# A change to a kernel

A Trainium2 kernel in raw Bass. Each change is traced through the code before it is run; then its result is given, and at the end why.

## The inputs

From the reference program:

~~~python
kernel_name = 'mk_hybrid_d1_jaxref_r4_2a12a3'
~~~

The reference program's inputs, by name, type and shape:

~~~text
L0_attn_a_x: float32 [8, 1024, 256]
L0_attn_a_ln_w: float32 [256]
L0_attn_a_ln_b: float32 [256]
L0_attn_a_Wq: float32 [256, 128]
L0_attn_a_Wk: float32 [256, 128]
L0_attn_a_Wv: float32 [256, 256]
L0_attn_a_gk_w1: float32 [256, 16]
L0_attn_a_gk_w2: float32 [16, 128]
L0_attn_a_gk_b2: float32 [128]
L0_attn_a_Wg: float32 [256, 256]
L0_attn_a_rms_w: float32 [16]
L0_attn_a_Wo: float32 [256, 256]
L0_attn_a_W1: float32 [256, 512]
L0_attn_a_b1: float32 [512]
L0_attn_a_W2: float32 [512, 256]
L0_attn_a_b2: float32 [256]
L0_attn_b_A: float32 [16, 16]
L0_attn_b_B: float32 [256, 16]
L0_attn_b_C: float32 [16, 256]
L0_attn_b_W_out: float32 [256, 256]
L0_attn_b_b_out: float32 [256]
L0_ffn_router_w: float32 [8, 256]
L0_ffn_expert_weights: float32 [8, 256, 256]
~~~

## The kernel

This version passes the check below. Parts that the changes do not touch are left out, as marked.

~~~python
from contextlib import ExitStack
import concourse.bass as bass
import numpy as np
from concourse import mybir
F32 = mybir.dt.float32
F32R = mybir.dt.float32r
U32 = mybir.dt.uint32
ALU = mybir.AluOpType
ACT = mybir.ActivationFunctionType
AX = mybir.AxisListType
P = 128
B, T, D = 8, 1024, 256
TS = 32
ROUNDS = T // TS
TOK = B * TS
TILES = TOK // P
BQ = B // TILES
KC = D // P
HEADS, DK, DV = 16, 8, 16
HQ = 4
J = HEADS // HQ
# ... lines 22 to 28 left out
NB = 3 * N
# ... lines 30 to 38 left out
STAGES = 8
SKEW = STAGES - 1
PEELED = STAGES
BANK = {"Y0": 3, "Z": 2, "QK": 6, "VG0": 2, "VG1": 0, "KT": 6, "SD": 0, "O": 4, "OG": 7, "WO": 7, "Y1": 6, "F1A": 3,
    "F1B": 6, "F2": 6, "T1": 2, "L1": 1, "G1_0": 7, "G1_1": 2, "G1_2": 3, "G1_3": 1, "G1_4": 7, "G1_5": 6, "G1_6": 0,
    "G1_7": 7, "TR": 3, "RB": 5, "RO": 4, "T2": 0, "L2": 0, "G2_0": 2, "G2_1": 1, "G2_2": 7, "G2_3": 3, "G2_4": 2, "G2_5": 1,
    "G2_6": 0, "G2_7": 6}
# ... lines 46 to 62 left out
C_ID, C_CAUSAL, C_HEAD, C_BLOCK, C_IOTA, C_RESET = 0, 128, 160, 164, 228, 236
# ... lines 64 to 79 left out
def build(nc, x, wts, out):
    ctx = ExitStack()
    with ctx:
        def sb(name, shape, dt=F32):
            return ctx.enter_context(nc.sbuf_tensor(name, shape, dt))
        sems = {}
        def sem(name):
            if name not in sems:
                sems[name] = ctx.enter_context(nc.semaphore(name))
            return sems[name]
        cst = sb("cst", [P, C_END])
        ident = cst[:, C_ID:C_ID + P]
        causal = cst[:, C_CAUSAL:C_CAUSAL + TS]
        headmask = cst[:, C_HEAD:C_HEAD + HQ]
# ... lines 94 to 103 left out
        cT, woutT, cw = sb("cT", [P, KC, NB]), sb("woutT", [P, KC, D]), sb("cw", [P, D], F32R)
# ... lines 105 to 117 left out
        y0, nrm = sb("y0", [P, TILES, D]), sb("nrm", [P, 2, TILES])
        hTs = sb("hTs", [P, 2, KC, TOK], F32R)
        zb, ge, glog, gcum, grel = (sb(n, [P, TOK]) for n in ("zb", "ge", "glog", "gcum", "grel"))
# ... lines 121 to 134 stand in the diff
        og = sb("og", [P, TILES, D])
        oTs = sb("oTs", [P, 2, KC, TOK], F32R)
        xag, xhat, res, xmid, y1 = (sb(n, [P, TILES, D]) for n in ("xag", "xhat", "res", "xmid", "y1"))
        st_f, mv_f, rf = sb("st_f", [P, TILES, 6]), sb("mv_f", [P, TILES, 2]), sb("rf", [P, 3, TILES])
        h2Ts = sb("h2Ts", [P, 2, KC, TOK], F32R)
        gT, gTs = sb("gT", [P, FB, TOK]), sb("gTs", [P, 2, FB, TOK], F32R)
# ... lines 141 to 170 left out
        hs = sb("hs", [P, B, TS], F32R)
        h_lead = sb("h_lead", [NB, B], F32R)
        ps = ctx.enter_context(nc.psum_tensor("ps", [P, 8, 512], F32))
        SD = BANK["SD"]
# ... lines 175 to 179 left out
        def bt(ap):
            return ap.rearrange("p (b t) -> p b t", t=TS)
# ... lines 182 to 197 left out
        def live(it, stage):
            return not isinstance(it, int) or 0 <= it - stage < ROUNDS
# ... lines 200 to 202 left out
        def readers(it, use):
            found = {}
            for order in BANK_ORDER.values():
                uses = [u for u, _, _ in order]
                if use in uses:
                    k, at, back = uses.index(use), it, 0
                    while not isinstance(at, int) or at >= 0:
                        k, at, back = (k - 1, at, back) if k else (len(order) - 1, at - 1, back + 1)
                        _, stage_, reader = order[k]
                        if live(at, stage_):
                            name, count = done_by(reader, cnt(at, stage_))
                            age = (back + stage_, -reader[2] if isinstance(reader, tuple) else 0)
                            if name not in found or age < found[name][0]:
                                found[name] = age, count
                            break
            return [(name, count) for name, (_, count) in found.items()]
# ... lines 219 to 223 left out
        def past(count):
            return max(count, 0) if isinstance(count, int) else count
        def value(eng, count):
            return past(count) if isinstance(count, int) else eng.to_reg(count)
# ... lines 228 to 236 left out
        def _(sp):
            def load_x(dst, n, name):
                for i in range(TILES):
                    sp.dma_start(dst[:, i, :], x[i * BQ:(i + 1) * BQ, bass.ds(n * TS, TS), :]).then_inc(sem(name), 16)
            def store(n):
                for i in range(TILES):
                    sp.dma_start(out[i * BQ:(i + 1) * BQ, bass.ds(n * TS, TS), :], m2.acc[:, i, :]).then_inc(sem("stored"), 16)
            load_x(xin, 0, "x_loaded")
            for dst, src in early_sync:
                sp.dma_start(dst, src).then_inc(sem("early"), 16)
            sp.wait_ge(sem("pads_zero"), 1)
            sp.wait_ge(sem("early"), EARLY)
            for dst, src in late_sync:
                sp.dma_start(dst, src).then_inc(sem("late"), 16)
            for dst, src in recurrence_weights:
                sp.dma_start(dst, src).then_inc(sem("a_loaded"), 16)
            sp.wait_ge(sem("spread_zero"), 1)
            def spread_v():
# ... lines 255 to 264 stand in the diff
                    spread, last, written = value(sp, c2), value(sp, c2 - 1), value(sp, c2 * 16)
                    sp.wait_ge(sem("pads_zero"), 1)
                    sp.wait_ge(sem("O11"), last)
                    sp.wait_ge(sem("vt1"), spread)
                    sp.wait_ge(sem("vt0"), spread)
                    sp.dma_start(vrow.rearrange("(i q) s c -> (q s) i c", q=BQ), vtok[:]).then_inc(sem("v_out"), 16)
# ... lines 271 to 281 stand in the diff
                if live(it, 0) and not (isinstance(it, int) and it == 0):
                    sp.wait_ge(sem("y0"), past(c0 - 1))
                    load_x(xin, it, "x_loaded")
                if live(it, 2):
                    sp.wait_ge(sem("res"), past(c2 - 1))
                    load_x(xag, it - 2, "x_again")
                if live(it, 7):
                    sp.wait_ge(sem("acc2"), c7 * VECTOR_GROUPS * 2)
                    store(it - 7)
            rounds(sp, body)
            sp.wait_ge(sem("stored"), 16 * TILES * ROUNDS)
        @block.gpsimd
        def _(pool):
# ... lines 295 to 303 left out
            g.memset(hs[ROW_LEAD:P].bitcast(F32), 1.0).then_inc(sem("zeros"), 1)
            pool.wait_ge(sem("zeros"), 2)
            g.memset(state[:], 0.0).then_inc(sem("pads_zero"), 1)
            pool.wait_ge(sem("pads_zero"), 1)
            pool.wait_ge(sem("spread_zero"), 1)
            def rstd(mv, buf, name, count, shift=False):
                g.tensor_scalar(buf[:, 0, :], mv[:, :, 1], EPS, 1.0, ALU.add, ALU.mult).then_inc(sem(f"var_{name}"), 1)
                pool.wait_ge(sem(f"var_{name}"), count)
                g.tensor_tensor(buf[:, 1, :], buf[:, 0, :], mhalf[:, 0:TILES], ALU.pow).then_inc(sem(f"rstd_{name}"), 1)
                if shift:
                    pool.wait_ge(sem(f"rstd_{name}"), count)
                    g.tensor_tensor(buf[:, 0, :], buf[:, 1, :], mv[:, :, 0], ALU.mult).then_inc(sem(f"mr_{name}"), 1)
                    target = value(pool, count)
                    pool.wait_ge(sem("pads_zero"), 1)
                    pool.wait_ge(sem(f"mr_{name}"), target)
                    g.tensor_scalar(buf[:, 2, :], buf[:, 0, :], -1.0, 1.0, ALU.mult, ALU.mult).then_inc(sem(f"shift_{name}"), 1)
            def inner_rstd(count):
# ... lines 321 to 323 left out
                g.tensor_tensor(ra[:, 2, :], ra[:, 1, :], ra[:, 1, :], ALU.mult).then_inc(sem("inner_step"), 1)
                pool.wait_ge(sem("inner_step"), past((count - 1) * STEPS + 1))
                g.tensor_tensor(ra[:, 3, :], ra[:, 2, :], mv_a[:, :, 1], ALU.mult).then_inc(sem("inner_step"), 1)
                target = value(pool, (count - 1) * STEPS + 2)
                pool.wait_ge(sem("pads_zero"), 1)
                pool.wait_ge(sem("inner_step"), target)
                g.tensor_scalar(ra[:, 4, :], ra[:, 3, :], EPS, 1.0, ALU.add, ALU.mult).then_inc(sem("inner_step"), 1)
# ... lines 331 to 333 left out
                g.tensor_tensor(ra[:, 6, :], ra[:, 5, :], ra[:, 1, :], ALU.mult).then_inc(sem("rstd_inner"), 1)
# ... lines 335 to 338 left out
            def keep_norm(count):
# ... lines 340 to 342 left out
                g.tensor_tensor(nrm[:, 0, :], mv_a[:, :, 0], one[:, 0:TILES], ALU.mult).then_inc(sem("nrm"), 1)
            def body(it):
                c0, c1, c2, c3, c4, c5, c6, c7 = (cnt(it, k) for k in range(STAGES))
# ... lines 346 to 348 left out
                if live(it, 2):
                    target = value(pool, c2)
                    pool.wait_ge(sem("pads_zero"), 1)
                    pool.wait_ge(sem("oss"), target)
                    g.tensor_scalar(omean[:], oss[:], 1.0 / DV, EPS, ALU.mult, ALU.add).then_inc(sem("omean"), 1)
# ... lines 354 to 361 left out
                if live(it, 4):
                    target = value(pool, c4)
                    pool.wait_ge(sem("pads_zero"), 1)
# ... lines 365 to 369 left out
                if live(it, 2):
                    pool.wait_ge(sem("onorm"), c2)
                    g.tensor_tensor(og[:].rearrange("p i d -> p (i d)"), onorm[:].rearrange("p h v -> p (h v)"),
                                         sg[:].rearrange("p i d -> p (i d)"), ALU.mult).then_inc(sem("og"), 1)
                if live(it, 1):
                    pool.wait_ge(sem("emid"), c1)
                    pool.wait_ge(sem("elast"), past(c1 - 1))
                    pool.wait_ge(sem("smid"), past(c1 - 1))
                    g.tensor_tensor(dec[:], emid[:], elast[:], ALU.mult).then_inc(sem("dec"), 1)
                if live(it, 2):
                    pool.wait_ge(sem("smid"), c2)
                    pool.wait_ge(sem("dstate"), c2)
                    g.tensor_tensor(state[:], smid[:], dstate[:], ALU.add).then_inc(sem("state"), 1)
                if live(it, 3):
                    pool.wait_ge(sem("res"), c3)
                    g.tensor_tensor(res[:], res[:], xmid[:], ALU.add).then_inc(sem("res_mid"), 1)
                if live(it, 1):
                    pool.wait_ge(sem("dec"), c1)
                    g.tensor_tensor(elast[:], eq[:, :, TS - 1], one[:, 0:1].broadcast_to([P, B]), ALU.mult).then_inc(sem("elast"), 1)
                if live(it, 0):
                    target = value(pool, c0)
                    pool.wait_ge(sem("pads_zero"), 1)
                    pool.wait_ge(sem("mv_a"), target)
                    inner_rstd(c0)
# ... lines 394 to 400 stand in the diff
                    pool.wait_ge(sem("pads_zero"), 1)
                    pool.wait_ge(sem("mv_m2"), target)
                    rstd(m2.mv, m2.r, "m2", c5, True)
                if live(it, 3):
                    target = value(pool, c3)
                    pool.wait_ge(sem("pads_zero"), 1)
                    pool.wait_ge(sem("mv_m1"), target)
                    rstd(m1.mv, m1.r, "m1", c3, True)
                if live(it, 2):
                    pool.wait_ge(sem("x1"), past(c2 - 1))
                    g.tensor_tensor(res[:], xag[:], b2[:].unsqueeze(1).broadcast_to([P, TILES, D]), ALU.add).then_inc(sem("res"), 1)
                    target = value(pool, c2)
                    pool.wait_ge(sem("pads_zero"), 1)
                    pool.wait_ge(sem("mv_f"), target)
                    rstd(mv_f, rf, "f", c2)
                if live(it, 3):
                    pool.wait_ge(sem("scaled1"), past((c3 - 1) * TILES + 1))
# ... lines 418 to 420 left out
        def _(act):
# ... lines 422 to 428 left out
            a.activation(wz[:, 0], ps[:, 1, 0:D].rearrange("p (c n) -> p c n", c=KC), ACT.Copy).then_inc(sem("weights_lead"), 1)
            act.wait_ge(sem("early"), EARLY)
            a.activation(wa[:, 0, 0:W_O], raw(0, W_O), ACT.Copy).then_inc(sem("weights_lead"), 1)
            for dst, src in late_scalar:
                act.dma_start(dst, src).then_inc(sem("late"), 16)
            act.wait_ge(sem("pads_zero"), 1)
            def split_late():
# ... lines 436 to 441 left out
                a.activation(cw_lead, ps[0:NB, BANK["RB"], 0:D], ACT.Copy).then_inc(sem("weights_lead"), 1)
                act.wait_ge(sem("weights_rest"), REST["scaled_out"])
                a.activation(wa[:, 0, W_O:W_END], raw(W_O, W_END - W_O), ACT.Copy).then_inc(sem("weights_lead"), 1)
                a.activation(rws[:, :, 0, :], rw[:], ACT.Copy).then_inc(sem("weights_lead"), 1)
            def split_experts():
                act.wait_ge(sem("experts"), 16)
                a.activation(we[:, 0, :], stage[:], ACT.Copy).then_inc(sem("weights_lead"), 1)
            def state_of(k, count):
                act.wait_ge(sem("rnn_mm"), past((count - 1) * TS + k + 1))
                a.activation(h_lead[:], ps[0:NB, BANK["RB"], k * B:(k + 1) * B], ACT.Tanh)
                a.activation(h_whole, ps[0:NB, BANK["RB"], k * B:(k + 1) * B], ACT.Tanh).then_inc(sem("rnn_tanh"), 1)
# ... lines 453 to 456 left out
            def affine(bank, name):
                for c in range(KC):
                    ins = a.activation(ps[:, bank, c * TOK:(c + 1) * TOK], ps[:, bank, c * TOK:(c + 1) * TOK], ACT.Identity,
                                       bias=lnb[:, c:c + 1], scale=lnw[:, c:c + 1])
                ins.then_inc(sem(name), 1)
            def scaled(m, i, bank):
                a.activation(m.part[:, i, 0, :], ps[:, bank, 0:D], ACT.Identity, bias=m.bias[:, i:i + 1], scale=m.coef[:, i, 0:1])
                return a.activation(m.part[:, i, 1, :], ps[:, bank, D:2 * D], ACT.Identity, scale=m.coef[:, i, 1:2])
            def gate_and_values(i, bank, count):
# ... lines 466 to 471 stand in the diff
                a.activation(eq[:], bt(grel[:]), ACT.Exp, scale=1.0 / GATE_NORM)
                a.activation(ek[:], bt(grel[:]), ACT.Exp, scale=-1.0 / GATE_NORM)
                a.activation(emid[:], bt(gcum[:])[:, :, MID], ACT.Exp, scale=1.0 / GATE_NORM).then_inc(sem("emid"), 1)
            def body(it):
                c0, c1, c2, c3, c4, c5, c6, c7 = (cnt(it, k) for k in range(STAGES))
# ... lines 477 to 487 left out
                if live(it, 4):
                    act.wait_ge(sem("h2T"), c4)
                    a.activation(h2Ts[:, 0], by_chunk("Y1"), ACT.Copy).then_inc(sem("h2T0"), 1)
# ... lines 491 to 499 left out
                if live(it, 3):
                    act.wait_ge(sem("O11"), c3)
                    a.activation(osq[:], ps[:, BANK["O"], :].rearrange("p (h v) -> p h v", v=DV), ACT.Square).then_inc(sem("osq"), 1)
                if live(it, 6):
                    state_of(17, c6)
                if live(it, 2):
                    act.wait_ge(sem("Z"), c2)
                    a.activation(zb[:], ps[:, BANK["Z"], 0:TOK], ACT.Identity, bias=b2g[:, 0:1]).then_inc(sem("zb"), 1)
# ... lines 508 to 543 left out
                if live(it, 4):
                    act.wait_ge(sem("gT"), c4)
                    a.activation(gTs[:, 0], gT[:], ACT.Copy).then_inc(sem("gT0"), 1)
# ... lines 547 to 565 left out
                if live(it, 5):
                    act.wait_ge(sem("TR"), c5)
                    a.activation(yrT[:].rearrange("p c (t b) -> p c b t", b=B),
                                 by_chunk("TR").rearrange("p c (b t) -> p c b t", t=TS), ACT.Copy).then_inc(sem("yrT"), 1)
# ... lines 570 to 580 stand in the diff
                if live(it, 2):
                    act.wait_ge(sem("KT"), c2)
                    a.activation(ktok[:], ps[:, BANK["KT"], 0:TOK].rearrange("p (i c) -> p i c", c=P), ACT.Copy).then_inc(sem("ktok"), 1)
                    if isinstance(it, int) and it == 2:
# ... lines 585 to 590 stand in the diff
                if live(it, 5):
                    state_of(1, c5)
                    state_of(2, c5)
                    state_of(3, c5)
                    state_of(4, c5)
                if live(it, 6):
                    act.wait_ge(sem("shift_m2"), c6)
                    normed(m2.y, m2.x, m2.r).then_inc(sem("ym2"), 1)
                if live(it, 5):
                    state_of(5, c5)
                if live(it, 4):
                    act.wait_ge(sem("shift_m1"), c4)
                    normed(m1.y, m1.x, m1.r).then_inc(sem("ym1"), 1)
                if live(it, 5):
                    state_of(6, c5)
                if live(it, 1):
                    act.wait_ge(sem("Y0"), c1)
# ... lines 608 to 610 left out
                if live(it, 4):
                    act.wait_ge(sem("T1"), c4)
                    a.activation(m1.yT[:, 0], by_chunk("T1"), ACT.Copy).then_inc(sem("lead1"), 1)
                if live(it, 1):
                    act.wait_ge(sem("hT"), c1)
                    a.activation(hTs[:, 0], by_chunk("Y0"), ACT.Copy).then_inc(sem("hT0"), 1)
                if live(it, 5):
                    state_of(8, c5)
                    state_of(9, c5)
                    act.wait_ge(sem("x3"), past(c5 - 1))
                    act.wait_ge(sem("mv_r"), c5)
                    a.activation(x2b[:], m1.acc[:], ACT.Copy).then_inc(sem("x2b"), 1)
# ... lines 623 to 626 left out
                if live(it, 6):
                    act.wait_ge(sem("T2"), c6)
                    a.activation(m2.yT[:, 0], by_chunk("T2"), ACT.Copy).then_inc(sem("lead2"), 1)
            rounds(act, body)
# ... lines 631 to 637 stand in the diff
            def split_early():
                dve.wait_ge(sem("weights_lead"), LEAD["gate"])
                v.tensor_tensor(wz[:, 1], ps[:, 1, 0:D].rearrange("p (c n) -> p c n", c=KC), wz[:, 0].bitcast(F32), ALU.subtract).then_inc(sem("weights_rest"), 1)
                dve.wait_ge(sem("weights_lead"), LEAD["early"])
                v.tensor_tensor(wa[:, 1, 0:W_O], raw(0, W_O), wa[:, 0, 0:W_O].bitcast(F32), ALU.subtract).then_inc(sem("weights_rest"), 1)
            def scale_out():
                dve.wait_ge(sem("late"), LATE)
                v.tensor_scalar(raw(W_O, KC * D), raw(W_O, KC * D), rmsw[:], 0.5, ALU.mult, ALU.mult).then_inc(sem("weights_rest"), 1)
# ... lines 646 to 650 left out
            def split_recurrence():
                dve.wait_ge(sem("weights_lead"), LEAD["recurrence_out"])
                dve.wait_ge(sem("a_loaded"), A_LOADED)
                v.tensor_scalar(a_signed, a_lead.bitcast(F32), lead_sign, None, ALU.mult).then_inc(sem("signed"), 1)
                v.tensor_scalar(cw_signed, cw_lead.bitcast(F32), lead_sign, None, ALU.mult).then_inc(sem("signed"), 1)
# ... lines 656 to 658 left out
                v.scalar_tensor_tensor(cw[0:NB, :], ps[0:NB, BANK["RB"], 0:D], whole_sign, cw_signed, ALU.mult, ALU.add).then_inc(sem("weights_rest"), 1)
            def split_state(k, count):
                dve.wait_ge(sem("rnn_tanh"), past((count - 1) * TS + k + 1))
                if k == 0:
                    dve.wait_ge(sem("RO"), past(count - 1))
                v.scalar_tensor_tensor(hs[0:NB, :, k], h_whole, keeps_rest, h_lead[:].bitcast(F32), ALU.mult, ALU.subtract).then_inc(sem("rnn_h"), 1)
# ... lines 665 to 668 left out
            def stats(src, st, mv, name, count):
# ... lines 670 to 673 left out
                dve.wait_ge(sem("pads_zero"), 1)
# ... lines 675 to 682 left out
            def combine(m, k, bank, count):
                i, pr = k // PAIRS, k % PAIRS
                before = (count - 1) * VECTOR_GROUPS + i * (PAIRS - 1) + pr - 1
                for e in (2 * pr, 2 * pr + 1):
                    if e > 2:
                        dve.wait_ge(sem(f"acc{m.s}"), past(before * 2 + e % 2))
                    v.scalar_tensor_tensor(m.acc[:, i, :], ps[:, bank, e % 2 * D:(e % 2 + 1) * D], m.coef[:, i, e:e + 1],
                                                m.acc[:, i, :], ALU.mult, ALU.add).then_inc(sem(f"acc{m.s}"), 1)
            def route(m, bank, count):
                halves = ps[:, bank, 0:TILES * 2 * E].rearrange("p (i s e) -> p i s e", s=2, e=E)
                v.tensor_copy(m.half[:], halves[:, :, 0, :]).then_inc(sem(f"half{m.s}"), 1)
                dve.wait_ge(sem(f"half{m.s}"), count)
                v.tensor_tensor(m.lg[:], m.half[:], halves[:, :, 1, :], ALU.add).then_inc(sem(f"lg{m.s}"), 1)
                target = value(dve, count)
                dve.wait_ge(sem("pads_zero"), 1)
# ... lines 698 to 702 left out
                dve.wait_ge(sem("pads_zero"), 1)
# ... lines 704 to 708 left out
                v.tensor_tensor(m.sub[:, :, E:E + TOPK], m.mx[:, :, 0:TOPK], top.broadcast_to([P, TILES, TOPK]), ALU.subtract).then_inc(sem(f"sub{m.s}"), 1)
            def weigh(m, count):
# ... lines 711 to 716 left out
                v.scalar_tensor_tensor(m.dens[:, 1, :], m.dens[:, 0, :], TOPK_EPS, m.two[:], ALU.mult, ALU.add).then_inc(sem(f"weigh{m.s}"), 1)
# ... lines 718 to 720 left out
                v.tensor_tensor(m.pk[:], m.p[:, :, E:E + TOPK], m.invs[:, 0, :].unsqueeze(2).broadcast_to([P, TILES, TOPK]), ALU.mult)
                v.tensor_tensor(m.wk[:], m.p[:, :, E:E + TOPK], m.invs[:, 1, :].unsqueeze(2).broadcast_to([P, TILES, TOPK]), ALU.mult).then_inc(sem(f"weigh{m.s}"), 1)
                dve.wait_ge(sem(f"weigh{m.s}"), past(count * STEPS))
                v.tensor_tensor(m.pw[:], m.pk[:], m.wk[:], ALU.mult).then_inc(sem(f"pw{m.s}"), 1)
                for i in range(TILES):
                    for k in range(TOPK):
                        ins = v.tensor_scalar(m.oh[:, k, i, :], iota, m.ixf[:, i, k:k + 1], m.wk[:, i, k:k + 1], ALU.is_equal, ALU.mult)
                ins.then_inc(sem(f"oh{m.s}"), 1)
                dve.wait_ge(sem(f"pw{m.s}"), count)
# ... lines 730 to 735 stand in the diff
                c0, c1, c2, c3, c4, c5, c6, c7 = (cnt(it, k) for k in range(STAGES))
                if live(it, 6):
                    split_state(23, c6)
# ... lines 739 to 746 left out
                if live(it, 3):
                    dve.wait_ge(sem("orstd"), c3)
                    v.tensor_tensor(onorm[:], ps[:, BANK["O"], :].rearrange("p (h v) -> p h v", v=DV),
                                         orstd[:].unsqueeze(2).broadcast_to([P, TILES * HEADS, DV]), ALU.mult).then_inc(sem("onorm"), 1)
                if live(it, 6):
                    split_state(25, c6)
                if live(it, 1):
                    dve.wait_ge(sem("x_loaded"), c1 * 16 * TILES)
                    dve.wait_ge(sem("nrm"), past(c1 - 1))
                    stats(xin, st_a, mv_a, "a", c1)
                if live(it, 6):
                    split_state(26, c6)
# ... lines 759 to 765 stand in the diff
                if live(it, 7):
                    dve.wait_ge(sem("moe2"), past((c7 - 1) * GROUPS + 4))
                    combine(m2, 3, BANK["G2_3"], c7)
                if live(it, 6):
                    split_state(28, c6)
                if live(it, 2):
                    dve.wait_ge(sem("vt1"), c2)
                    dve.wait_ge(sem("og"), past(c2 - 1))
                    v.scalar_tensor_tensor(sg[:, 1, :], th[:, 1, :], 1.0, ps[:, BANK["VG1"], D:2 * D], ALU.add, ALU.mult).then_inc(sem("sg1"), 1)
# ... lines 775 to 790 left out
                if live(it, 2):
                    dve.wait_ge(sem("QK"), c2)
                    dve.wait_ge(sem("emid"), c2)
                    v.scalar_tensor_tensor(qt[:], ps[:, BANK["QK"], 0:TOK], QSCALE, eq[:].rearrange("p b t -> p (b t)"), ALU.mult, ALU.mult).then_inc(sem("qt"), 1)
                    dve.wait_ge(sem("vt0"), c2)
                    v.scalar_tensor_tensor(sg[:, 0, :], th[:, 0, :], 1.0, ps[:, BANK["VG0"], D:2 * D], ALU.add, ALU.mult).then_inc(sem("sg0"), 1)
                if live(it, 3):
                    dve.wait_ge(sem("oT_lead"), c3)
# ... lines 799 to 801 left out
                if live(it, 6):
                    dve.wait_ge(sem("RO"), c6)
                    dve.wait_ge(sem("x2b"), c6)
                    v.tensor_tensor(m2.x[:].rearrange("p i d -> p (i d)"), ps[:, BANK["RO"], :], x2b[:].rearrange("p i d -> p (i d)"), ALU.add).then_inc(sem("x3"), 1)
                if live(it, 5):
                    split_state(1, c5)
                if live(it, 6):
                    dve.wait_ge(sem("x3"), c6)
# ... lines 810 to 812 left out
                if live(it, 1):
                    dve.wait_ge(sem("rstd_inner"), c1)
# ... lines 815 to 824 left out
                    dve.wait_ge(sem("x1"), c4)
                    stats(m1.x, m1.st, m1.mv, "m1", c4)
                if live(it, 5):
# ... lines 828 to 839 stand in the diff
                                         blockmask.unsqueeze(1).unsqueeze(1).broadcast_to([P, TILES, BQ, HQ * DV]),
                                         ALU.mult).then_inc(sem("dstate"), 1)
                    if isinstance(it, int) and it == 2:
                        split_late()
                        split_recurrence()
                    if isinstance(it, int) and it == 3:
                        split_experts(0)
                        split_experts(1)
                if live(it, 3):
                    dve.wait_ge(sem("WO"), c3)
                    dve.wait_ge(sem("res_mid"), past(c3 - 1))
# ... lines 851 to 853 left out
                if live(it, 3):
                    dve.wait_ge(sem("xmid"), c3)
# ... lines 856 to 863 left out
                if live(it, 1):
                    dve.wait_ge(sem("hT0"), c1)
# ... lines 866 to 869 left out
                if live(it, 3):
                    dve.wait_ge(sem("rstd_f"), c3)
# ... lines 872 to 893 left out
                if live(it, 3):
                    dve.wait_ge(sem("h2T0"), c3)
# ... lines 896 to 957 left out
                if live(it, 1):
                    dve.wait_ge(sem("grel"), c1)
# ... lines 960 to 968 left out
        def _(pe):
# ... lines 970 to 974 left out
            pe.wait_ge(sem("pads_zero"), 1)
# ... lines 976 to 1000 left out
            def step(k, count):
                if k:
                    pe.wait_ge(sem("rnn_h"), past((count - 1) * TS + k))
                recur(k).then_inc(sem("rnn_mm"), 1)
            def logits(m, bank):
                for i in range(TILES):
                    for c in range(KC):
                        rows, o = slice(i * P, (i + 1) * P), i * 2 * E
                        t.matmul(ps[:, bank, o:o + 2 * E], m.yT[:, 0, c, rows], rws[:, c].rearrange("p s e -> p (s e)"),
                                 start=(c == 0), stop=False, skip_group_check=True)
                        ins = t.matmul(ps[:, bank, o:o + E], m.yT[:, 1, c, rows], rws[:, c, 0, :],
                                       start=False, stop=(c == KC - 1), skip_group_check=True)
                return ins
            def scores(i):
                for q in range(BQ):
# ... lines 1016 to 1023 stand in the diff
                    r = slice(q * 32, q * 32 + 32)
                    for j in range(J):
                        ins = t.matmul(ps[32 * j:32 * j + 32, SD + q, TOK + i * HQ * DV:TOK + (i + 1) * HQ * DV],
# ... lines 1027 to 1044 stand in the diff
                filling = isinstance(it, int) and it < PEELED - 1
                filled = isinstance(it, int) and it < PEELED
                if live(it, 2):
                    pe.wait_ge(sem("y0"), c2)
                    for name, count in readers(it, "Y0"):
                        pe.wait_ge(sem(name), count)
                    transposed(BANK["Y0"], y0).then_inc(sem("Y0"), 1)
                if live(it, 5):
                    pe.wait_ge(sem("ym1"), c5)
                    for name, count in readers(it, "T1"):
                        pe.wait_ge(sem(name), count)
                    transposed(BANK["T1"], m1.y).then_inc(sem("T1"), 1)
# ... lines 1057 to 1072 stand in the diff
                        pe.wait_ge(sem(name), count)
                    transposed(BANK["T2"], m2.y).then_inc(sem("T2"), 1)
                if live(it, 5):
                    pe.wait_ge(sem("yT1"), c5)
                    for name, count in readers(it, "L1"):
# ... lines 1078 to 1095 left out
                if live(it, 5):
                    for name, count in readers(it, "G1_1"):
# ... lines 1098 to 1101 left out
                if live(it, 5):
                    for name, count in readers(it, "G1_2"):
                        pe.wait_ge(sem(name), count)
# ... lines 1105 to 1112 stand in the diff
                    for name, count in readers(it, "G1_3"):
                        pe.wait_ge(sem(name), count)
                    moe(m1, 3, BANK["G1_3"]).then_inc(sem("moe1"), 1)
                if live(it, 6):
                    step(14, c6)
                if live(it, 5):
                    for name, count in readers(it, "G1_4"):
# ... lines 1120 to 1123 left out
                if live(it, 7):
                    pe.wait_ge(sem("yT2"), c7)
                    for name, count in readers(it, "L2"):
                        pe.wait_ge(sem(name), count)
                    logits(m2, BANK["L2"]).then_inc(sem("L2"), 1)
# ... lines 1129 to 1135 stand in the diff
                    pe.wait_ge(sem("hTs"), c2)
                    for name, count in readers(it, "Z"):
                        pe.wait_ge(sem(name), count)
                    product(ps[:, BANK["Z"], 0:TOK], lambda p, c: wz[:, p, c, :], lambda p, c: hTs[:, p, c, :], KC).then_inc(sem("Z"), 1)
                if live(it, 6):
                    step(17, c6)
                if live(it, 5):
                    for name, count in readers(it, "G1_5"):
# ... lines 1144 to 1232 left out
                if live(it, 3):
                    pe.wait_ge(sem("og"), c3)
# ... lines 1235 to 1258 left out
                if live(it, 2):
                    pe.wait_ge(sem("kt"), c2)
                    for name, count in readers(it, "KT"):
                        pe.wait_ge(sem(name), count)
                    for i in range(TILES):
                        ins = t.transpose(ps[:, BANK["KT"], i * P:(i + 1) * P], kt[:, i * P:(i + 1) * P], ident)
                    ins.then_inc(sem("KT"), 1)
                    if isinstance(it, int) and it == 2:
                        recurrence_out()
                if live(it, 6):
                    pe.wait_ge(sem("rnn_h"), c6 * TS)
                    for name, count in readers(it, "RO"):
# ... lines 1271 to 1286 stand in the diff
                    for name, count in readers(it, "F2"):
# ... lines 1288 to 1297 stand in the diff
                    ins = product(ps[:, BANK["F2"], 1 * D:2 * D], lambda p, f: gTs[:, p, f, 1 * P:2 * P],
                                  lambda p, f: wcols(W_2, p, f, D, 0, D), FB)
                    ins.then_inc(sem("F2"), 1)
                if live(it, 5):
                    step(3, c5)
                if live(it, 2):
                    target = value(pe, c2)
                    pe.wait_ge(sem("pads_zero"), 1)
# ... lines 1306 to 1316 left out
                if live(it, 2):
                    state_update(1).then_inc(sem("DS1"), 1)
# ... lines 1319 to 1362 left out
~~~

## The check

Each version is built for the chip and then run in the instruction-level simulator with its race detector on. The run must end, and the outputs must be finite and agree with the reference within bounds. A version can fail by a data race, a semaphore race, a deadlock, NaN or inf, wrong values, a read of memory that it has not written, or a refusal by the build. The simulator fills memory that was never written with NaN and refuses most reads of bytes that still belong to an earlier tile. The race detector takes semaphore waits and drains, with what follows from them, as order. Queue order serves between TensorE's matmuls and transposes, except in the row-tile case below; on another engine it does not order a compute instruction's write after an earlier compute instruction's read, whatever the distance. It also counts as data races, when nothing orders them, two engines on one PSUM bank and 32-partition quadrant, reads included; two matmuls from different row tiles of one tiling mode into one bank and quadrant; and two Pool instructions in which different Q7 cores both read or both write the same 16 partitions, the cores being counted from each operand's start partition. A wait on an engine's compute instruction covers its earlier compute instructions. Most reads of SBUF or PSUM bytes last written under another tensor's name are refused, padding included.

## Change 1, to the kernel above

~~~diff
--- before.py
+++ after.py
@@ -121,14 +121,14 @@
         eq, ek = sb("eq", [P, B, TS]), sb("ek", [P, B, TS])
         emid, elast, dec = sb("emid", [P, B]), sb("elast", [P, B]), sb("dec", [P, B])
         qt, kt = sb("qt", [P, TOK]), sb("kt", [P, TOK])
-        kx = sb("kx", [P, B, HQ, TS])
+        qx = sb("qx", [P, B, HQ, TS])
         ktok = sb("ktok", [P, TILES, P])
         vtok, th, sg = (sb(n, [P, TILES, D]) for n in ("vtok", "th", "sg"))
-        att = sb("att", [P, J, B, TS])
+        att, atx = sb("att", [P, TILES, HQ, J * TS]), sb("atx", [P, B, J * TS])
         vrow = nc.dram_tensor("vrow", (B, TS, D), F32, kind="Internal").ap()
+        arow = nc.dram_tensor("arow", (B, TS, HQ, J * TS), F32, kind="Internal").ap()
         vx = sb("vx", [P, B, HQ, J * DV])
         state, dstate = (sb(n, [P, B, HQ * DV]) for n in ("state", "dstate"))
-        sx = sb("sx", [P, B, D])
         osq, onorm = (sb(n, [P, TILES * HEADS, DV]) for n in ("osq", "onorm"))
         smid = sb("smid", [P, B, HQ * DV])
         oss, omean, orstd = (sb(n, [P, TILES * HEADS]) for n in ("oss", "omean", "orstd"))
@@ -255,10 +255,9 @@
                 for h in range(HQ):
                     cols = slice(h * J * DV, (h + 1) * J * DV)
                     sp.dma_start(vx[h * TS:(h + 1) * TS, :, h, :], vrow[:, :, cols].rearrange("b s c -> s b c")).then_inc(sem("v_spread"), 16)
-            def spread_state():
-                for j in range(J):
-                    r = slice(32 * j, 32 * j + 32)
-                    sp.dma_start(sx[r, :, j * HQ * DV:(j + 1) * HQ * DV], smid[r]).then_inc(sem("sx"), 16)
+            def spread_scores():
+                for h in range(HQ):
+                    sp.dma_start(atx[h * TS:(h + 1) * TS], arow[:, :, h, :].rearrange("b s c -> s b c")).then_inc(sem("att_spread"), 16)
             def body(it):
                 c0, c2, c7 = (cnt(it, k) for k in (0, 2, 7))
                 if live(it, 2):
@@ -271,11 +270,13 @@
                     sp.wait_ge(sem("pads_zero"), 1)
                     sp.wait_ge(sem("v_out"), written)
                     spread_v()
-                    copied = value(sp, c2)
+                    masked, kept = value(sp, 2 * c2), value(sp, c2 * 16)
                     sp.wait_ge(sem("pads_zero"), 1)
-                    sp.wait_ge(sem("O11"), past(c2 - 1))
-                    sp.wait_ge(sem("smid"), copied)
-                    spread_state()
+                    sp.wait_ge(sem("att"), masked)
+                    sp.dma_start(arow.rearrange("(i q) s h c -> (q s) i (h c)", q=BQ), att[:].rearrange("p i h c -> p i (h c)")).then_inc(sem("att_out"), 16)
+                    sp.wait_ge(sem("pads_zero"), 1)
+                    sp.wait_ge(sem("att_out"), kept)
+                    spread_scores()
                 if isinstance(it, int) and it == 2:
                     sp.wait_ge(sem("weights_rest"), REST["late"])
                     sp.dma_start(stage[:].rearrange("p (c e d) -> p c e d", c=KC, e=E), wts["experts"]).then_inc(sem("experts"), 16)
@@ -394,7 +395,7 @@
                 if live(it, 1):
                     pool.wait_ge(sem("dec"), c1)
                     pool.wait_ge(sem("state"), past(c1 - 1))
-                    pool.wait_ge(sem("sx"), past((c1 - 1) * 16 * J))
+                    pool.wait_ge(sem("DS1"), past(c1 - 1))
                     g.tensor_tensor(smid[:], state[:], dec[:].unsqueeze(2).broadcast_to([P, B, HQ * DV]), ALU.mult).then_inc(sem("smid"), 1)
                 if live(it, 5):
                     target = value(pool, c5)
@@ -466,6 +467,10 @@
                 act.wait_ge(sem(f"VG{i}"), count)
                 a.activation(th[:, i, :], ps[:, bank, D:2 * D], ACT.Tanh, scale=0.5)
                 a.activation(by_head(i), ps[:, bank, 0:D].rearrange("p (j h v) -> p j h v", j=J, h=HQ), ACT.Copy).then_inc(sem(f"vt{i}"), 1)
+            def read_out(j):
+                o = TOK + TILES * HQ * DV
+                return a.activation(ps[:, BANK["O"], :].rearrange("p (i j c) -> p j i c", i=TILES, j=J)[:, j:j + 2],
+                                    ps[:, SD + j:SD + j + 2, o:o + TILES * HQ * DV].rearrange("p j (i c) -> p j i c", i=TILES), ACT.Copy)
             def decays(count):
                 act.wait_ge(sem("elast"), past(count - 1))
                 act.wait_ge(sem("gclip"), count)
@@ -570,11 +575,11 @@
                 if live(it, 6):
                     state_of(31, c6)
                 if live(it, 2):
-                    act.wait_ge(sem("kt"), c2)
+                    act.wait_ge(sem("qt"), c2)
                     act.wait_ge(sem("DS1"), past(c2 - 1))
                     for h in range(HQ):
-                        ins = a.activation(kx[:, :, h, :], bt(kt[:]), ACT.Identity, scale=headmask[:, h:h + 1])
-                    ins.then_inc(sem("kx"), 1)
+                        ins = a.activation(qx[:, :, h, :], bt(qt[:]), ACT.Identity, scale=headmask[:, h:h + 1])
+                    ins.then_inc(sem("qx"), 1)
                     gate_and_values(0, BANK["VG0"], c2)
                 if live(it, 5):
                     state_of(0, c5)
@@ -585,6 +590,15 @@
                         split_late()
                     if isinstance(it, int) and it == 3:
                         split_experts()
+                if live(it, 2):
+                    act.wait_ge(sem("DS1"), c2)
+                    if live(it, 6):
+                        act.wait_ge(sem("x3"), c6)
+                    act.wait_ge(sem("onorm"), past(c2 - 1))
+                    read_out(2).then_inc(sem("inter"), 1)
+                if live(it, 2):
+                    act.wait_ge(sem("att"), past(2 * c2 - 1))
+                    read_out(0).then_inc(sem("inter"), 1)
                 if live(it, 3):
                     act.wait_ge(sem("OG"), c3)
                     a.activation(oTs[:, 0], by_chunk("OG"), ACT.Copy).then_inc(sem("oT_lead"), 1)
@@ -631,7 +645,6 @@
         @block.vector
         def _(dve):
             v = nc.vector
-            v.memset(sx[:], 0.0)
             v.memset(vx[:], 0.0).then_inc(sem("spread_zero"), 1)
             dve.wait_ge(sem("spread_zero"), 1)
             dve.wait_ge(sem("pads_zero"), 1)
@@ -730,6 +743,10 @@
                 v.tensor_reduce(m.bias[:], m.pw[:], AX.X, ALU.add)
                 dve.wait_ge(sem(f"oh{m.s}"), count)
                 v.tensor_tensor(m.coef[:], m.oh[:, 0], m.oh[:, 1], ALU.add).then_inc(sem(f"coef{m.s}"), 1)
+            def mask_scores(j):
+                return v.tensor_tensor(att[:].rearrange("p i h (j t) -> p j (i h) t", j=J)[:, j:j + 2],
+                                       ps[:, SD + j:SD + j + 2, 0:TOK].rearrange("p j (x t) -> p j x t", t=TS),
+                                       causal.unsqueeze(1).unsqueeze(1).broadcast_to([P, 2, B, TS]), ALU.mult)
             def rest(parts, whole, name):
                 v.tensor_tensor(parts[:, 1], whole, parts[:, 0].bitcast(F32), ALU.subtract).then_inc(sem(name), 1)
             def body(it):
@@ -759,7 +776,7 @@
                 if live(it, 2):
                     dve.wait_ge(sem("QK"), c2)
                     dve.wait_ge(sem("emid"), c2)
-                    dve.wait_ge(sem("kx"), past(c2 - 1))
+                    dve.wait_ge(sem("DS1"), past(c2 - 1))
                     v.tensor_tensor(kt[:], ps[:, BANK["QK"], TOK:2 * TOK], ek[:].rearrange("p b t -> p (b t)"), ALU.mult).then_inc(sem("kt"), 1)
                 if live(it, 6):
                     split_state(27, c6)
@@ -828,12 +845,14 @@
                     split_state(4, c5)
                 if live(it, 2):
                     dve.wait_ge(sem("DS1"), c2)
-                    v.tensor_tensor(att[:], ps[:, SD:SD + J, 0:TOK].rearrange("p j (b t) -> p j b t", t=TS),
-                                         causal.unsqueeze(1).unsqueeze(1).broadcast_to([P, J, B, TS]), ALU.mult).then_inc(sem("att"), 1)
+                    mask_scores(0).then_inc(sem("att"), 1)
+                if live(it, 2):
+                    dve.wait_ge(sem("inter"), past(2 * c2 - 1))
+                    mask_scores(2).then_inc(sem("att"), 1)
                 if live(it, 5):
                     split_state(5, c5)
                 if live(it, 2):
-                    dve.wait_ge(sem("att"), c2)
+                    dve.wait_ge(sem("inter"), 2 * c2)
                     dve.wait_ge(sem("state"), past(c2 - 1))
                     v.tensor_tensor(dstate[:].rearrange("p (i q) c -> p i q c", q=BQ),
                                          ps[:, SD:SD + BQ, TOK:TOK + TILES * HQ * DV].rearrange("p q (i c) -> p i q c", i=TILES),
@@ -1016,8 +1035,17 @@
                     b = i * BQ + q
                     for j in range(J):
                         r = slice(32 * j, 32 * j + 32)
-                        ins = t.matmul(ps[:, SD + j, b * TS:(b + 1) * TS], kx[r, b, :, :].rearrange("p h t -> p (h t)"),
-                                       qt[r, b * TS:(b + 1) * TS], start=True, stop=True)
+                        ins = t.matmul(ps[32 * q:32 * q + 32, SD + j, i * P:(i + 1) * P], kt[r, b * TS:(b + 1) * TS],
+                                       qx[r, b, :, :].rearrange("p h t -> p (h t)"), start=True, stop=True)
+                return ins
+            def read_state(i):
+                o = TOK + TILES * HQ * DV + i * HQ * DV
+                for q in range(BQ):
+                    b = i * BQ + q
+                    for j in range(J):
+                        r = slice(32 * j, 32 * j + 32)
+                        ins = t.matmul(ps[32 * q:32 * q + 32, SD + j, o:o + HQ * DV], qt[r, b * TS:(b + 1) * TS], smid[r, b, :],
+                                       start=True, stop=True)
                 return ins
             def state_update(i):
                 for q in range(BQ):
@@ -1027,18 +1055,13 @@
                                        ktok[r, i, 32 * j:32 * j + 32],
                                        vtok[r, i, :].rearrange("p (h j v) -> p j h v", j=J, h=HQ)[:, j], start=True, stop=True)
                 return ins
-            def attend(i, half):
-                r = lambda q: slice(q * 32, q * 32 + 32)
-                if half == 0:
+            def attend(i, first):
+                for j in range(J):
                     for q in range(BQ):
-                        b = i * BQ + q
-                        t.matmul(ps[r(q), BANK["O"], i * D:(i + 1) * D], qt[:, b * TS:(b + 1) * TS], sx[:, b, :],
-                                 start=True, stop=False, skip_group_check=True)
-                for j in range(half * J // 2, (half + 1) * J // 2):
-                    for q in range(BQ):
-                        b = i * BQ + q
-                        ins = t.matmul(ps[r(q), BANK["O"], i * D + j * HQ * DV:i * D + (j + 1) * HQ * DV], att[:, j, b, :],
-                                       vx[:, b, :, j * DV:(j + 1) * DV], start=False, stop=(j == J - 1), skip_group_check=True)
+                        b, o = i * BQ + q, i * D + j * HQ * DV
+                        ins = t.matmul(ps[q * 32:q * 32 + 32, BANK["O"], o:o + HQ * DV], atx[:, b, j * TS:(j + 1) * TS],
+                                       vx[:, b, :, j * DV:(j + 1) * DV], start=(first and i == 0 and j == 0), stop=(j == J - 1),
+                                       skip_group_check=True)
                 return ins
             def body(it):
                 c0, c1, c2, c3, c4, c5, c6, c7 = (cnt(it, k) for k in range(STAGES))
@@ -1057,16 +1080,12 @@
                 if live(it, 6):
                     step(7, c6)
                 if live(it, 3):
-                    pe.wait_ge(sem("sx"), c3 * 16 * J)
-                    pe.wait_ge(sem("att"), c3)
+                    pe.wait_ge(sem("att_spread"), c3 * 16 * HQ)
                     pe.wait_ge(sem("v_spread"), c3 * 16 * HQ)
-                    for name, count in readers(it, "O"):
-                        pe.wait_ge(sem(name), count)
-                    attend(0, 0)
+                    pe.wait_ge(sem("inter"), 2 * c3)
+                    attend(0, isinstance(it, int) and it == 3)
                 if live(it, 6):
                     step(8, c6)
-                if live(it, 3):
-                    attend(0, 1)
                 if live(it, 7):
                     pe.wait_ge(sem("ym2"), c7)
                     for name, count in readers(it, "T2"):
@@ -1105,8 +1124,6 @@
                     moe(m1, 2, BANK["G1_2"]).then_inc(sem("moe1"), 1)
                 if live(it, 6):
                     step(12, c6)
-                if live(it, 3):
-                    attend(1, 0)
                 if live(it, 6):
                     step(13, c6)
                 if live(it, 5):
@@ -1129,7 +1146,7 @@
                 if live(it, 6):
                     step(16, c6)
                 if live(it, 3):
-                    attend(1, 1).then_inc(sem("O11"), 1)
+                    attend(1, False).then_inc(sem("O11"), 1)
                 if live(it, 2):
                     if isinstance(it, int) and it == 2:
                         pe.wait_ge(sem("weights_rest"), REST["early"])
@@ -1271,16 +1288,16 @@
                         pe.wait_ge(sem(name), count)
                     for i in range(TILES):
                         ins = t.matmul(ps[:, BANK["RO"], i * D:(i + 1) * D],
-                                       hs[:, i * BQ:(i + 1) * BQ, :].rearrange("p b t -> p (b t)"), cw[:], start=True, stop=True)
+                                       hs[:, i * BQ:(i + 1) * BQ, :].rearrange("p b t -> p (b t)"), cw[:], start=(i == 0), stop=True,
+                                       skip_group_check=True)
                     ins.then_inc(sem("RO"), 1)
                 if live(it, 5):
                     step(0, c5)
                 if live(it, 2):
-                    free = [(name, value(pe, count)) for name, count in readers(it, "SD")]
-                    pe.wait_ge(sem("pads_zero"), 1)
-                    for name, count in free:
-                        pe.wait_ge(sem(name), count)
-                    pe.wait_ge(sem("kx"), c2)
+                    pe.wait_ge(sem("smid"), c2)
+                    pe.wait_ge(sem("qx"), c2)
+                    for name, count in readers(it, "SD"):
+                        pe.wait_ge(sem(name), count)
                     scores(0)
                 if live(it, 4):
                     pe.wait_ge(sem("gTs"), c4)
@@ -1288,10 +1305,14 @@
                         pe.wait_ge(sem(name), count)
                     product(ps[:, BANK["F2"], 0 * D:1 * D], lambda p, f: gTs[:, p, f, 0 * P:1 * P],
                                   lambda p, f: wcols(W_2, p, f, D, 0, D), FB)
+                if live(it, 2):
+                    scores(1)
                 if live(it, 5):
                     step(1, c5)
                 if live(it, 2):
-                    scores(1)
+                    read_state(0)
+                if live(it, 2):
+                    read_state(1)
                 if live(it, 5):
                     step(2, c5)
                 if live(it, 4):
~~~

### Trace

1. Hunks in order.
 - Buffers: `kx` becomes `qx`; `att` is now `[P, TILES, HQ, J*TS]`; `atx` and DRAM `arow` are new; `sx` goes.
 - SP: `spread_state` becomes `spread_scores`. It waits `att` at `2*c2`, writes `arow` (`att_out`), then `atx` (`att_spread`).
 - Pool: `smid` waits `DS1` instead of `sx`.
 - ACT: `read_out(j)` copies PSUM banks SD+j, SD+j+1 into bank 4. `qx` is built from `qt`. Two read-out blocks go in after `ktok` and before `oT_lead`.
 - DVE: the `sx` memset goes; `mask_scores(0)` and `mask_scores(2)` replace one mask; `kt` waits `DS1`; `dstate` waits `inter`.
 - PE: `scores` has new operands, `read_state` is new, `attend` accumulates on bank 4, RO's second matmul has start false, and waits and issue positions move.

2. Bank geometry. B=8, TOK=256, TILES=2, BQ=4, J=4, and SD=0 gives banks 0 to 3. `scores` fills columns 0:256. The `dstate` operand occupies 256:384. `read_state` starts at 256+128=384 and ends at 512, so the 512 fp32 of a bank are exactly used. Can two row tiles meet in one bank? `scores` and `read_state` both take rows 32j and write bank SD+j. `state_update` takes `ktok[r, ...]` and writes `SD + q`; its `r` is `slice(q * 32, q * 32 + 32)`. Bank n only sees row tile n. Closed.

3. Layout of the scores. The matmul yields partitions (q s) and columns (h t) per tile i. `mask_scores` stores them as `i h (j t)`, where (i h) merges because the i stride is HQ times the h stride. `arow.rearrange("(i q) s h c -> (q s) i (h c)")` keeps b = i*4+q. `spread_scores` writes `atx[h*32:(h+1)*32, b, :]` for h=0..3, so all 128 partitions are written. `attend` contracts (h s) against the block-diagonal `vx`. The arithmetic agrees.

4. Does the ScalarE seed in bank 4 survive the matmuls? The Trainium skill (PSUM) says that ScalarE writes do not change `has_written`, and that a matmul without `first_mm` adds only where the bit is set. At it=3, `start=(first and i == 0 and j == 0)` clears the four quadrants, so the seed is overwritten. That seed is the read-out of `smid` for round 0, where `state` was memset to 0, so it is zero. Afterwards all 512 columns carry set bits. RO starts with i=0, which clears the bank. With `start=(i == 0)`, i=1 overwrites its clear columns and sets them. All bits stand again before the next seed. Closed.

5. Reuse of buffers. `qx` waits `DS1` at c2-1. `kt` waits the same. `qt` waits `QK`, which PE issues after the previous round's reads. The ACT read of `qt` is followed by `qx`, on which PE waits. `att`, `arow` and `atx` are rewritten only after `DS1` at c2, and PE reaches that after `attend` waited on `att_spread` for the previous round. No race appears there.

6. Collisions between ACT and DVE on banks 0 to 3. `read_out(2)` reads banks 2,3 while `mask_scores(0)` reads 0,1. The second halves cross through `inter` at 2*c2-1 and `att` at 2*c2-1, and `dstate` waits `inter` at 2*c2. The banks are kept apart. This handshake makes ACT wait on DVE inside the body, so the order of the surrounding instructions on both engines matters.

7. First trip, it=2: c2=1, stages 3, 5 and 6 are not live. ACT: `DS1`>=1, `onorm`>=0, `read_out(2)` gives `inter`=1, then `att`>=1. DVE: `DS1`>=1, `mask_scores(0)` gives `att`=1, `inter`>=1, `mask_scores(2)` gives `att`=2. ACT `read_out(0)` gives `inter`=2, then `dstate` runs. This trip has no cycle in the printed handshake.

8. Next trip, it=3: c2=2, c3=1, stage 3 now live. ACT program order after `ktok` is:
 - `act.wait_ge(sem("DS1"), c2)`, `read_out(2)` giving `inter`=3;
 - `act.wait_ge(sem("att"), past(2 * c2 - 1))`, that is `att` >= 3;
 - `read_out(0)`, then `act.wait_ge(sem("OG"), c3)` and the copy into `oTs[:, 0]` with `.then_inc(sem("oT_lead"), 1)`.

 DVE program order is:
 - after `qt` and `sg0`, `dve.wait_ge(sem("oT_lead"), c3)`, that is `oT_lead` >= 1;
 - later, below `x3`, `x1` and `split_state(4, c5)`, `mask_scores(0).then_inc(sem("att"), 1)`.

 Can DVE reach `att`=3 before that wait? After it=2 `att` stands at 2, and its third increment is printed after the `oT_lead` wait. Can `oT_lead` reach 1 before ACT's wait? Its printed increment is the copy after `read_out(0)`, for round 0. ACT waits for `att`=3 from DVE; DVE waits for `oT_lead`=1 from ACT. Neither can advance.

9. Might the two bodies be skewed so that the DVE wait belongs to a later ACT trip? `c3` is cnt(3, 3) = 1 in both, and the two lines are in `body(it)` of the same it. Queue order on each engine keeps a wait in front of everything behind it, so the cycle is real on every schedule.

10. The same placement fails again later. At it=5, DVE has `split_state(1, c5)` to `split_state(4, c5)` before `mask_scores(0)`, and each waits on `rnn_tanh`. ACT issues `state_of(1, c5)` to `state_of(4, c5)` after `read_out(0)`, which waits for `att`. At it=6 `read_out(2)` also waits `x3` at c6, which DVE issues behind the `oT_lead` wait. These agree with the finding and are not reached first.

11. Remaining places. SP waits `att` at 2*c2 before `load_x` and `store`, so it stalls too. The position of `split_state(0, c5)` and the reader named for SD in `BANK_ORDER` are in left-out lines; the cycle of step 8 needs neither. The operands of `read_out` and `mask_scores` have at most three free dims and one PSUM input, so no refusal shows.

12. Weighing. Layout, accumulation bits and bank separation hold. The certain fault is the ACT/DVE cycle at it=3, between `att` >= 3 and `oT_lead` >= 1. No earlier race or bad value was found in the printed lines. The forecast is a deadlock in the fourth peeled trip.

Verdict before the run: it deadlocks (chance of passing: 3 in 100).

### Result

The version deadlocked.

~~~text
DeadlockException: Deadlock detected!
simulate(): machine quiescent with 47 timeline(s) still parked — deadlock:
  core 0 I-121: parked on SemWait { wait: SyncWait { sync_type: semaphore, id: 112, ant_name: Some("att"), wait_mode: sem_ge_imm, wait_value: Some(4), wait_reg: None }, receive_overhead_ns: 0 }
  core 0 I-1428: parked on SemWait { wait: SyncWait { sync_type: semaphore, id: 134, ant_name: Some("DS1"), wait_mode: sem_ge_imm, wait_value: Some(2), wait_reg: None }, receive_overhead_ns: 4 }
  core 0 I-3261: parked on SemWait { wait: SyncWait { sync_type: semaphore, id: 188, ant_name: Some("oT_lead"), wait_mode: sem_ge_imm, wait_value: Some(1), wait_reg: None }, receive_overhead_ns: 7 }
  core 0 I-496: parked on SemWait { wait: SyncWait { sync_type: semaphore, id: 142, ant_name: Some("mv_f"), wait_mode: sem_ge_imm, wait_value: Some(1), wait_reg: None }, receive_overhead_ns: 35 }
[cut]
~~~

## Trying a fix

In the cut message DVE is parked on `oT_lead` >= 1, SP on `att` >= 4 and Pool on `mv_f` >= 1. ACT is parked on `DS1` >= 2, before the `att` >= 3 of step 8. The new read-out blocks stand before ACT's `oT_lead` copy. PE likely waits for the rest of `oTs`, which DVE makes after `oT_lead`, ahead of `DS1`. Without that link, step 8's cycle remains. From it=5, PE's `step(1, c5)` to `step(3, c5)` before `DS1` also need ACT's later `state_of` calls, and `mask_scores(0)` needs `state_of(4, c5)`. The read-outs must follow `oT_lead` and `state_of(4, c5)`, yet precede `state_of(6, c5)`, whose input needs `split_state(5, c5)` behind the masks. Placing them directly after `state_of(4, c5)` meets both bounds.

~~~diff
--- before.py
+++ after.py
@@ -591,4 +591,12 @@
                     if isinstance(it, int) and it == 3:
                         split_experts()
+                if live(it, 3):
+                    act.wait_ge(sem("OG"), c3)
+                    a.activation(oTs[:, 0], by_chunk("OG"), ACT.Copy).then_inc(sem("oT_lead"), 1)
+                if live(it, 5):
+                    state_of(1, c5)
+                    state_of(2, c5)
+                    state_of(3, c5)
+                    state_of(4, c5)
                 if live(it, 2):
                     act.wait_ge(sem("DS1"), c2)
@@ -600,12 +608,4 @@
                     act.wait_ge(sem("att"), past(2 * c2 - 1))
                     read_out(0).then_inc(sem("inter"), 1)
-                if live(it, 3):
-                    act.wait_ge(sem("OG"), c3)
-                    a.activation(oTs[:, 0], by_chunk("OG"), ACT.Copy).then_inc(sem("oT_lead"), 1)
-                if live(it, 5):
-                    state_of(1, c5)
-                    state_of(2, c5)
-                    state_of(3, c5)
-                    state_of(4, c5)
                 if live(it, 6):
                     act.wait_ge(sem("shift_m2"), c6)
~~~

`oT_lead` and the first recurrence states no longer wait for `DS1` or `att`, and DVE can reach both masks. `read_out(2)` still precedes `state_of(6, c5)`, so `split_state(5, c5)` stays reachable. The bank handshake and counts are unchanged. The remaining risk is a later fault that the early stop hid: the new `smid` and `qt` waits, or a reader named in the left-out `BANK_ORDER`. The printed order supports a pass more than a second fault. Chance of passing: 77 in 100.

The patched version passed the check.

The run confirms the new place; it was not run on a chip. The patch cures the cycle and keeps the whole change. The try guessed at PE's left-out lines. `step(1, c5)` needs `state_of(0, c5)`, which already preceded the read-outs. The two bounds are too wide for the pair. In the printed lines only `read_out(0)` must follow `state_of(4, c5)`; `read_out(2)` is tied to `state_of(2, c5)`. Only `read_out(2)` must precede `state_of(6, c5)`, because `split_state(5, c5)` stands behind `inter` at `2*c2-1`, not at `2*c2`.

## Why change 1 failed

The rule comes from the code and the message: a wait holds everything behind it on its engine. Before the change no printed `DS1` wait for the current round and no printed `att` wait stood ahead of ScalarE's `oT_lead` copy, so DVE's `oT_lead` wait did not depend on the current round's `DS1` or `att`. The change put both waits ahead of that copy. The Trainium skill (PSUM) gives ScalarE and VectorE strict FIFO queues, so a chip would hang too.

The trace in hindsight. The forecast was right. Step 8 decided it, and its cycle is sound: `att` stands at 2 and both engines are in it=3. The run stopped earlier: with DVE parked on `oT_lead` and Pool on `mv_f`, the wait for `DS1` >= 2 is ACT's, so "`read_out(2)` giving `inter`=3" was not reached, nor was ACT's wait for `att` >= 3. The step did not ask whether PE could deliver that `DS1`; those lines are partly left out. Step 11's stalled SP is confirmed. Step 10's it=5 and it=6 cycles were not run; the patched version has neither. The failing run does not test steps 3 to 6; the patched version passed with those lines unchanged, which agrees with them.

To carry over. When a cross-engine handshake is inserted into in-order bodies, list for each new wait what its producer engine must pass first, follow those waits in turn through the other engines, and check that none of the counts they need is incremented only behind the new wait. Do this for the first trip in which each later stage becomes live.
